# A change to a kernel

A Trainium2 kernel in raw Bass. Each change is traced through the code before it is run; then its result is given, and at the end why.

## The inputs

From the reference program:

~~~python
kernel_name = 'mk_dlrm_tower_d1_rec_r8_43e828'
~~~

The reference program's inputs, by name, type and shape:

~~~text
dense_ctx: float32 [512, 16]
ids: int32 [512, 39]
tbl_0: float32 [125000, 32]
tbl_1: float32 [1000, 32]
tbl_2: float32 [1250, 32]
tbl_3: float32 [12500, 32]
tbl_4: float32 [1250, 32]
tbl_5: float32 [12500, 32]
tbl_6: float32 [125000, 32]
tbl_7: float32 [1250, 32]
tbl_8: float32 [1250, 32]
tbl_9: float32 [12500, 32]
tbl_10: float32 [125000, 32]
tbl_11: float32 [125000, 32]
tbl_12: float32 [12500, 32]
tbl_13: float32 [1000, 32]
tbl_14: float32 [12500, 32]
tbl_15: float32 [125000, 32]
tbl_16: float32 [12500, 32]
tbl_17: float32 [12500, 32]
tbl_18: float32 [12500, 32]
tbl_19: float32 [1250, 32]
tbl_20: float32 [12500, 32]
tbl_21: float32 [12500, 32]
tbl_22: float32 [1250, 32]
tbl_23: float32 [125000, 32]
tbl_24: float32 [1000, 32]
tbl_25: float32 [12500, 32]
tbl_26: float32 [12500, 32]
tbl_27: float32 [1000, 32]
tbl_28: float32 [1000, 32]
tbl_29: float32 [12500, 32]
tbl_30: float32 [12500, 32]
tbl_31: float32 [1000, 32]
tbl_32: float32 [1000, 32]
tbl_33: float32 [1000, 32]
tbl_34: float32 [12500, 32]
tbl_35: float32 [1250, 32]
tbl_36: float32 [12500, 32]
tbl_37: float32 [12500, 32]
tbl_38: float32 [1250, 32]
W_top1: float32 [757, 512]
b_top1: float32 [512]
W_top2: float32 [512, 256]
b_top2: float32 [256]
W_top3: float32 [256, 1]
L0_rec_w: float32 [32, 741, 32]
~~~

## The kernel

This version passes the check below.

~~~python
import numpy as np
from contextlib import ExitStack
import concourse.bass as bass
import concourse.mybir as mybir
BATCH = 512
ITEMS = 39
DIM = 32
DENSE = 16
HIDDEN1 = 512
HIDDEN2 = 256
LANES = 128
QUAD = 4
BATCH_TILES = BATCH // LANES
BLOCKS = -(-ITEMS // QUAD)
LAST_BLOCK = BLOCKS - 1
LAST = ITEMS - 1
CHUNK_TILES = 16
STAGED = CHUNK_TILES // QUAD
WINDOW = 2 * DIM + QUAD
M1 = HIDDEN1 // LANES
M2 = HIDDEN2 // LANES
def pair_index(i, j):
    return i * (2 * ITEMS - i - 1) // 2 + j - i - 1
def mixed_of(n):
    return n // 2 if n < LAST_BLOCK else LAST_BLOCK // 2
def plan_tiles():
    lower_inside = [(3, {1: 1, 2: 2}), (0, {3: 3}), (1, {0: 0})]
    lower_mixed = (2, {0: 0, 1: 1})
    upper_inside = [(1, {0: 0, 3: 3}), (2, {1: 1}), (3, {2: 2})]
    upper_mixed = (0, {2: 2, 3: 3})
    def moved(n, one):
        return QUAD * n + one[0], {q: QUAD * n + i for q, i in one[1].items()}
    tiles = []
    for j in range(ITEMS):
        n = j // QUAD
        tiles += [(("block", b), [(j, {q: QUAD * b + q for q in range(QUAD)})]) for b in range(n)]
        if j % QUAD == QUAD - 1:
            upper = n % 2 or n == LAST_BLOCK - 1
            inside = upper_inside if upper else lower_inside
            tiles.append((("block", n), [moved(n, one) for one in inside]))
            if n % 2:
                tiles.append((("mixed", mixed_of(n)), [moved(n - 1, lower_mixed), moved(n, upper_mixed)]))
        elif j == LAST - 1:
            tiles.append((("mixed", mixed_of(n)), [moved(n, (1, {0: 0})), moved(n - 1, upper_mixed)]))
        elif j == LAST:
            tiles.append((("block", n), [moved(n, lower_mixed)]))
    return [t for k in range(0, len(tiles), 2) for t in sorted(tiles[k:k + 2], key=lambda t: factor_slot(t[0]))]
def factor_slot(factor):
    kind, k = factor
    return k if kind == "block" else BLOCKS + k % MIXED_SLOTS
MIXED_SLOTS = 2
MIXED = mixed_of(LAST_BLOCK) + 1
TILES = plan_tiles()
N_TILES = len(TILES)
PASSES = [(s, j, pairs) for s, (factor, passes) in enumerate(TILES) for j, pairs in passes]
UNITS = N_TILES // 2
ROUNDS = -(-N_TILES // QUAD)
W_CHUNKS = -(-len(PASSES) // CHUNK_TILES)
W_SLOTS = 2
CHUNK_ROUNDS = DIM // QUAD
Z_CHUNKS = -(-ROUNDS // CHUNK_ROUNDS)
Z_LAST_ROUND = [min(CHUNK_ROUNDS * (c + 1), ROUNDS) - 1 for c in range(Z_CHUNKS)]
DENSE_HALF = DENSE // 2
DENSE_ROW = DIM - DENSE_HALF
assert N_TILES % QUAD == 2 and QUAD * (ROUNDS - 1) <= DIM * (Z_CHUNKS - 1) + DENSE_ROW
PRODUCT_SLOTS = 4
SPLIT_SLOTS = 3
SPLITS_PER_PAIR = 4
assert {tuple(sorted((i, j))) for s, j, pairs in PASSES for i in pairs.values()} == {
    (i, j) for j in range(ITEMS) for i in range(j)}
def units_before(c):
    return PASSES[min(CHUNK_TILES * (c + 1), len(PASSES)) - 1][0] // 2 + 1
def z_place(s):
    r = s // QUAD
    return r // CHUNK_ROUNDS, s % QUAD, QUAD * (r % CHUNK_ROUNDS)
def first_round(wanted):
    return min(s for s, t in enumerate(TILES) if wanted(t)) // QUAD
def plan_turns():
    early, late = [[] for _ in range(ROUNDS)], [[] for _ in range(ROUNDS)]
    pairs = [(j, j + 1) for j in range(0, LAST - 2, 2)] + [(LAST - 2,), (LAST - 1,), (LAST,)]
    for pair in pairs:
        use = first_round(lambda t: any(j in pair for j, _ in t[1]))
        early[max(use - 1, 0)].append(("items", pair))
    for n in range(BLOCKS):
        use = first_round(lambda t: t[0] == ("block", n) or t[0] == ("mixed", mixed_of(n)) and n * QUAD in
                          [i - i % QUAD for _, p in t[1] for i in p.values()])
        late[max(use - 1, 0)].append(("block", n))
    return early, late
EARLY_TURNS, LATE_TURNS = plan_turns()
TURN_ORDER = [t for r in range(ROUNDS) for t in EARLY_TURNS[r] + LATE_TURNS[r]]
TURN_INDEX = {t: k for k, t in enumerate(TURN_ORDER)}
ITEM_TURN = {j: TURN_INDEX[t] for t in TURN_ORDER if t[0] == "items" for j in t[1]}
ITEM_PAIRS = [t[1] for t in TURN_ORDER if t[0] == "items"]
LAST_TURN_ROUND = max(r for r in range(ROUNDS) if EARLY_TURNS[r] or LATE_TURNS[r])
MIXED_UNIT = {t[0][1]: s // 2 for s, t in enumerate(TILES) if t[0][0] == "mixed"}
def plan_fillers():
    fillers, queue = [None] * ROUNDS, []
    for r in range(ROUNDS):
        if r - 2 in Z_LAST_ROUND[:-1]:
            queue += [(m, Z_LAST_ROUND.index(r - 2)) for m in range(2)]
        if r == LAST_TURN_ROUND + 1:
            assert r - 2 >= Z_LAST_ROUND[-2]
            queue += [(2, c) for c in range(Z_CHUNKS - 1)]
        if queue and not LATE_TURNS[r]:
            fillers[r] = queue.pop(0)
    return fillers, queue
FILLERS, UNFILLED = plan_fillers()
def build(nc, dense_t, ids, tables, w_tiles, w1, b1, w2, b2, w3, identity, summing, placing, out):
    f32 = mybir.dt.float32
    f32r = mybir.dt.float32r
    ALU = mybir.AluOpType
    ACT = mybir.ActivationFunctionType
    with ExitStack() as stack:
        def sbuf(name, shape, dtype=f32):
            return stack.enter_context(nc.sbuf_tensor(name, shape, dtype))
        def psum(name, shape):
            return stack.enter_context(nc.psum_tensor(name, shape, f32))
        def sem(name):
            return stack.enter_context(nc.semaphore(name))
        ids_sb = sbuf("ids_sb", [LANES, BATCH_TILES, ITEMS], mybir.dt.int32)
        identity_sb = sbuf("identity_sb", [LANES, LANES])
        identity_r = sbuf("identity_r", [LANES, LANES], f32r)
        summing_sb = sbuf("summing_sb", [LANES, WINDOW])
        placing_sb = sbuf("placing_sb", [DENSE, 2, DIM])
        dense_sb = sbuf("dense_sb", [DENSE, BATCH])
        rows_sb = sbuf("rows_sb", [LANES, BLOCKS, BATCH_TILES, QUAD, DIM])
        split_sb = sbuf("split_sb", [LANES, SPLIT_SLOTS, BATCH_TILES, 2, 2, DIM], f32r)
        stack_sb = sbuf("stack_sb", [LANES, ITEMS, BATCH], f32r)
        factor_sb = sbuf("factor_sb", [LANES, BLOCKS + MIXED_SLOTS, BATCH])
        w_raw = sbuf("w_raw", [LANES, 2, STAGED * LANES])
        w_head = sbuf("w_head", [LANES, 2, STAGED * LANES], f32r)
        w_rest = sbuf("w_rest", [LANES, 2, STAGED * LANES], f32r)
        w_parts = nc.dram_tensor("w_parts", (2, W_CHUNKS, LANES, STAGED * LANES), f32).ap()
        w_sb = sbuf("w_sb", [LANES, W_SLOTS, CHUNK_TILES, LANES], f32r)
        product_sb = sbuf("product_sb", [LANES, PRODUCT_SLOTS, 2, BATCH])
        z_sb = sbuf("z_sb", [LANES, Z_CHUNKS, BATCH])
        w1_sb = sbuf("w1_sb", [LANES, Z_CHUNKS, HIDDEN1])
        w2_sb = sbuf("w2_sb", [LANES, M1, HIDDEN2])
        w3_sb = sbuf("w3_sb", [LANES, M2])
        b1_sb = sbuf("b1_sb", [LANES, M1])
        b2_sb = sbuf("b2_sb", [LANES, M2])
        y_sb = sbuf("y_sb", [1, BATCH])
        rows_flat = rows_sb[:].rearrange("p n t q d -> p (n t q d)")
        hidden1_sb = rows_flat[:, 0:M1 * BATCH].rearrange("p (m b) -> p m b", m=M1)
        hidden2_sb = rows_flat[:, M1 * BATCH:(M1 + M2) * BATCH].rearrange("p (m b) -> p m b", m=M2)
        u_ps = psum("u_ps", [LANES, 4, BATCH])
        z_ps = psum("z_ps", [LANES, BATCH])
        turn_ps = psum("turn_ps", [LANES, BATCH])
        hidden_ps = psum("hidden_ps", [LANES, 2, BATCH])
        ending = 2 * ((UNITS - 1) % 2)
        free = 2 - ending
        hidden1_ps = [hidden_ps[:, 0, :], hidden_ps[:, 1, :], turn_ps[:], u_ps[:, free, :]]
        hidden2_ps = [u_ps[:, free + 1, :], u_ps[:, ending, :]]
        y_ps = u_ps[0:1, ending + 1, :]
        ids_loaded = sem("ids_loaded")
        constants_loaded = sem("constants_loaded")
        identity_rounded = sem("identity_rounded")
        tail_loaded = sem("tail_loaded")
        gathered = [sem(f"gathered_{j}") for j in range(ITEMS)]
        heads_cut = sem("heads_cut")
        rests_cut = sem("rests_cut")
        turned = sem("turned")
        lifted = sem("lifted")
        mixed_made = sem("mixed_made")
        w_loaded = [sem(f"w_loaded_{s}") for s in range(2)]
        w_heads_cut = sem("w_heads_cut")
        w_rests_cut = sem("w_rests_cut")
        w_stored = [sem(f"w_stored_{s}") for s in range(2)]
        w_spread = [sem(f"w_spread_{s}") for s in range(W_SLOTS)]
        u_made = sem("u_made")
        multiplied = sem("multiplied")
        summed = sem("summed")
        z_kept = sem("z_kept")
        last_block_cleared = sem("last_block_cleared")
        hidden1_made = sem("hidden1_made")
        hidden1_kept = sem("hidden1_kept")
        hidden2_made = sem("hidden2_made")
        hidden2_kept = sem("hidden2_kept")
        y_made = sem("y_made")
        y_kept = sem("y_kept")
        stored = sem("stored")
        TAIL_LOADS = 7 * 16
        block = stack.enter_context(nc.Block())
        def w_chunks_before(turn):
            p = ITEM_PAIRS.index(turn[1])
            first = W_SLOTS + SPLITS_PER_PAIR * (p - 1)
            return range(min(first, W_CHUNKS) if p else 0, min(first + SPLITS_PER_PAIR, W_CHUNKS))
        def pair_rows(pair):
            q = pair[0] % QUAD
            return rows_sb[:, pair[0] // QUAD, :, q:q + len(pair), :]
        @block.gpsimd
        def _(pool):
            pool.wait_ge(ids_loaded, 16)
            for j in range(ITEMS):
                for t in range(BATCH_TILES):
                    pool.indirect_dma_start(
                        rows_sb[:, j // QUAD, t, j % QUAD, :], None, tables[j],
                        bass.IndirectOffsetOnAxis(ap=ids_sb[:, t, j:j + 1], axis=0),
                    ).then_inc(gathered[j], 16)
        @block.sync
        def _(sp):
            sp.dma_start(ids_sb[:], ids.rearrange("(t p) f -> p t f", p=LANES)).then_inc(ids_loaded, 16)
            for c in range(2):
                sp.dma_start(w_raw[:, c, :], w_tiles[c]).then_inc(w_loaded[c], 16)
            sp.dma_start(identity_sb[:], identity).then_inc(constants_loaded, 16)
            sp.dma_start(summing_sb[:], summing).then_inc(constants_loaded, 16)
            def store_parts(c):
                sp.wait_ge(w_heads_cut, c + 1)
                sp.dma_start(w_parts[0, c], w_head[:, c % 2, :].bitcast(f32)).then_inc(w_stored[c % 2], 16)
                sp.wait_ge(w_rests_cut, c + 1)
                sp.dma_start(w_parts[1, c], w_rest[:, c % 2, :].bitcast(f32)).then_inc(w_stored[c % 2], 16)
                if c + 2 < W_CHUNKS:
                    sp.dma_start(w_raw[:, c % 2, :], w_tiles[c + 2]).then_inc(w_loaded[c % 2], 16)
            def spread(c):
                sp.wait_ge(w_stored[c % 2], 32 * (c // 2 + 1))
                if c >= W_SLOTS:
                    sp.wait_ge(u_made, units_before(c - W_SLOTS))
                for copy in range(QUAD):
                    sp.dma_start(
                        w_sb[DIM * copy:DIM * (copy + 1), c % W_SLOTS, :, :].bitcast(f32)
                        .rearrange("a (g t) m -> a g (t m)", g=QUAD),
                        w_parts[copy // 2, c].rearrange("(g a) m -> a g m", g=QUAD),
                    ).then_inc(w_spread[c % W_SLOTS], 16)
            for c in range(W_SLOTS):
                store_parts(c)
            for c in range(W_SLOTS):
                spread(c)
            for c in range(W_SLOTS, W_CHUNKS):
                store_parts(c)
            sp.dma_start(w1_sb[:], w1.rearrange("c p n -> p c n")).then_inc(tail_loaded, 16)
            sp.dma_start(w2_sb[:], w2.rearrange("(m p) n -> p m n", p=LANES)).then_inc(tail_loaded, 16)
            sp.dma_start(w3_sb[:], w3).then_inc(tail_loaded, 16)
            sp.dma_start(b1_sb[:], b1).then_inc(tail_loaded, 16)
            sp.dma_start(b2_sb[:], b2).then_inc(tail_loaded, 16)
            sp.dma_start(dense_sb[:], dense_t).then_inc(tail_loaded, 16)
            sp.dma_start(placing_sb[:], placing).then_inc(tail_loaded, 16)
            for c in range(W_SLOTS, W_CHUNKS):
                spread(c)
            sp.wait_ge(y_kept, 1)
            sp.dma_start(out, y_sb[:]).then_inc(stored, 16)
            sp.wait_ge(stored, 16)
        @block.scalar
        def _(act):
            def cut_w_heads(c):
                act.wait_ge(w_loaded[c % 2], 16 * (c // 2 + 1))
                if c >= 2:
                    act.wait_ge(w_stored[c % 2], 32 * (c // 2))
                act.activation(w_head[:, c % 2, :], w_raw[:, c % 2, :], ACT.Copy).then_inc(w_heads_cut, 1)
            def cut_item_heads(turn):
                pair = turn[1]
                p = ITEM_PAIRS.index(pair)
                if p >= SPLIT_SLOTS:
                    act.wait_ge(turned, TURN_INDEX["items", ITEM_PAIRS[p - SPLIT_SLOTS]] + 1)
                for j in pair:
                    act.wait_ge(gathered[j], 16 * BATCH_TILES)
                act.activation(split_sb[:, p % SPLIT_SLOTS, :, 0:len(pair), 0, :], pair_rows(pair),
                               ACT.Copy).then_inc(heads_cut, 1)
            def lift(turn):
                kind, k = turn
                act.wait_ge(turned, TURN_INDEX[turn] + 1)
                if kind == "items":
                    for i, j in enumerate(k):
                        for low in (0, 2 * DIM):
                            last = act.activation(stack_sb[low:low + 2 * DIM, j, :],
                                                  turn_ps[2 * DIM * i:2 * DIM * (i + 1), :], ACT.Copy)
                    last.then_inc(lifted, 1)
                elif k < LAST_BLOCK:
                    act.activation(factor_sb[:, k, :], turn_ps[:], ACT.Copy).then_inc(lifted, 1)
                else:
                    act.activation(factor_sb[0:2 * DIM, k, :], turn_ps[0:2 * DIM, :],
                                   ACT.Copy).then_inc(lifted, 1)
            def mix(m):
                lower, upper = (2 * m, 2 * m + 1) if 2 * m + 1 < LAST_BLOCK else (LAST_BLOCK, 2 * m)
                act.wait_ge(lifted, max(TURN_INDEX["block", n] for n in (lower, upper)) + 1)
                if m >= MIXED_SLOTS:
                    act.wait_ge(multiplied, MIXED_UNIT[m - MIXED_SLOTS] + 1)
                for low, n in ((0, lower), (2 * DIM, upper)):
                    last = act.activation(factor_sb[low:low + 2 * DIM, factor_slot(("mixed", m)), :],
                                          factor_sb[low:low + 2 * DIM, n, :], ACT.Copy)
                last.then_inc(mixed_made, 1)
            def keep_z(c):
                act.wait_ge(summed, Z_LAST_ROUND[c] + 1)
                act.activation(z_sb[:, c, :], z_ps[:], ACT.Copy).then_inc(z_kept, 1)
            act.wait_ge(constants_loaded, 32)
            act.activation(identity_r[:], identity_sb[:], ACT.Copy).then_inc(identity_rounded, 1)
            for turn in EARLY_TURNS[0]:
                for c in w_chunks_before(turn):
                    cut_w_heads(c)
                cut_item_heads(turn)
                lift(turn)
            for r in range(ROUNDS):
                if r:
                    for turn in EARLY_TURNS[r]:
                        lift(turn)
                for turn in EARLY_TURNS[r + 1] if r + 1 < ROUNDS else []:
                    for c in w_chunks_before(turn):
                        cut_w_heads(c)
                    cut_item_heads(turn)
                for turn in LATE_TURNS[r]:
                    lift(turn)
                    if turn[1] % 2:
                        mix(mixed_of(turn[1]))
                if r - 1 in Z_LAST_ROUND:
                    keep_z(Z_LAST_ROUND.index(r - 1))
            keep_z(Z_CHUNKS - 1)
            act.wait_ge(tail_loaded, TAIL_LOADS)
            for m in range(M1):
                act.wait_ge(hidden1_made, m + 1)
                act.activation(hidden1_sb[:, m, :], hidden1_ps[m], ACT.Relu,
                               bias=b1_sb[:, m:m + 1]).then_inc(hidden1_kept, 1)
            for m in range(M2):
                act.wait_ge(hidden2_made, m + 1)
                act.activation(hidden2_sb[:, m, :], hidden2_ps[m], ACT.Relu,
                               bias=b2_sb[:, m:m + 1]).then_inc(hidden2_kept, 1)
            act.wait_ge(y_made, 1)
            act.activation(y_sb[:], y_ps, ACT.Copy).then_inc(y_kept, 1)
        @block.vector
        def _(dve):
            dve.memset(factor_sb[2 * DIM:LANES, LAST_BLOCK, :], 0.0).then_inc(last_block_cleared, 1)
            def cut_w_rests(c):
                dve.wait_ge(w_heads_cut, c + 1)
                dve.tensor_tensor(w_rest[:, c % 2, :], w_raw[:, c % 2, :], w_head[:, c % 2, :].bitcast(f32),
                                  ALU.subtract).then_inc(w_rests_cut, 1)
            def cut_item_rests(turn):
                p, pair = ITEM_PAIRS.index(turn[1]), turn[1]
                slot = split_sb[:, p % SPLIT_SLOTS, :, 0:len(pair)]
                dve.wait_ge(heads_cut, p + 1)
                dve.tensor_tensor(slot[:, :, :, 1, :], pair_rows(pair), slot[:, :, :, 0, :].bitcast(f32),
                                  ALU.subtract).then_inc(rests_cut, 1)
            def multiply(k):
                factors = [TILES[s][0] for s in (2 * k, 2 * k + 1)]
                low, high = (factor_slot(f) for f in factors)
                if low == high:
                    factor = factor_sb[:, low:low + 1, :].broadcast_to([LANES, 2, BATCH])
                else:
                    factor = factor_sb[:, low:high + 1:high - low, :]
                dve.wait_ge(u_made, k + 1)
                for f in factors:
                    if f[0] == "block":
                        dve.wait_ge(lifted, TURN_INDEX[f] + 1)
                    else:
                        dve.wait_ge(mixed_made, f[1] + 1)
                    if f == ("block", LAST_BLOCK):
                        dve.wait_ge(last_block_cleared, 1)
                if k >= PRODUCT_SLOTS:
                    dve.wait_ge(summed, (k - PRODUCT_SLOTS) // 2 + 1)
                half = 2 * (k % 2)
                dve.tensor_tensor(product_sb[:, k % PRODUCT_SLOTS, :, :], u_ps[:, half:half + 2, :],
                                  factor, ALU.mult).then_inc(multiplied, 1)
            for turn in EARLY_TURNS[0]:
                for c in w_chunks_before(turn):
                    cut_w_rests(c)
                cut_item_rests(turn)
            for r in range(ROUNDS):
                multiply(2 * r)
                for turn in EARLY_TURNS[r + 1] if r + 1 < ROUNDS else []:
                    for c in w_chunks_before(turn):
                        cut_w_rests(c)
                    cut_item_rests(turn)
                if 2 * r + 1 < UNITS:
                    multiply(2 * r + 1)
        @block.tensor
        def _(pe):
            def turn(what):
                kind, k = what
                pe.wait_ge(lifted, TURN_INDEX[what])
                if kind == "items":
                    pe.wait_ge(rests_cut, ITEM_PAIRS.index(k) + 1)
                    for t in range(BATCH_TILES):
                        source = split_sb[:, ITEM_PAIRS.index(k) % SPLIT_SLOTS, t, 0:len(k)]
                        last = nc.tensor.matmul(turn_ps[0:2 * DIM * len(k), LANES * t:LANES * (t + 1)],
                                                source.rearrange("p i h d -> p (i h d)"), identity_r[:],
                                                start=True, stop=True)
                else:
                    items = QUAD if k < LAST_BLOCK else 2
                    for j in range(QUAD * k, QUAD * k + items):
                        pe.wait_ge(gathered[j], 16 * BATCH_TILES)
                    for t in range(BATCH_TILES):
                        last = nc.tensor.transpose(turn_ps[0:items * DIM, LANES * t:LANES * (t + 1)],
                                                   rows_sb[:, k, t, 0:items, :].rearrange("p q d -> p (q d)"),
                                                   identity_sb[:])
                last.then_inc(turned, 1)
            first_pass = [0]
            for _, passes in TILES:
                first_pass.append(first_pass[-1] + len(passes))
            def contract(k):
                if k >= 2:
                    pe.wait_ge(multiplied, k - 1)
                for s in (2 * k, 2 * k + 1):
                    passes = TILES[s][1]
                    for n, (j, _) in enumerate(passes):
                        c, slot = divmod(first_pass[s] + n, CHUNK_TILES)
                        if slot == 0:
                            pe.wait_ge(w_spread[c % W_SLOTS], 16 * QUAD * (c // W_SLOTS + 1))
                        pe.wait_ge(lifted, ITEM_TURN[j] + 1)
                        last = nc.tensor.matmul(u_ps[:, s % 4, :], w_sb[:, c % W_SLOTS, slot, :],
                                                stack_sb[:, j, :],
                                                start=n == 0, stop=n == len(passes) - 1)
                last.then_inc(u_made, 1)
            def place_dense():
                pe.wait_ge(tail_loaded, TAIL_LOADS)
                pe.wait_ge(z_kept, Z_CHUNKS - 1)
                for half in range(2):
                    group = QUAD - 2 + half
                    nc.tensor.matmul(z_ps[DIM * group:DIM * (group + 1), :], placing_sb[:, half, :], dense_sb[:],
                                     start=True, stop=False, tile_position=(0, DIM * group))
            def add_up(r):
                tiles = range(QUAD * r, min(QUAD * (r + 1), N_TILES))
                pe.wait_ge(multiplied, tiles[-1] // 2 + 1)
                for s in tiles:
                    chunk, group, row = z_place(s)
                    if row == 0 and chunk:
                        pe.wait_ge(z_kept, chunk)
                    dense = chunk == Z_CHUNKS - 1 and group >= QUAD - 2
                    last = nc.tensor.matmul(
                        z_ps[DIM * group:DIM * (group + 1), :],
                        summing_sb[:, DIM - row:2 * DIM - row],
                        product_sb[:, (s // 2) % PRODUCT_SLOTS, s % 2, :],
                        start=row == 0 and not dense, stop=s + QUAD >= N_TILES or z_place(s + QUAD)[0] > chunk,
                        tile_position=(0, DIM * group))
                last.then_inc(summed, 1)
            def layer1(m, c):
                pe.wait_ge(z_kept, c + 1)
                if m == 2:
                    pe.wait_ge(lifted, len(TURN_ORDER))
                last = nc.tensor.matmul(hidden1_ps[m], w1_sb[:, c, LANES * m:LANES * (m + 1)], z_sb[:, c, :],
                                        start=c == 0, stop=c == Z_CHUNKS - 1)
                if c == Z_CHUNKS - 1:
                    last.then_inc(hidden1_made, 1)
            pe.wait_ge(constants_loaded, 32)
            pe.wait_ge(identity_rounded, 1)
            for r in range(ROUNDS):
                for what in EARLY_TURNS[r]:
                    turn(what)
                contract(2 * r)
                for what in LATE_TURNS[r]:
                    turn(what)
                if FILLERS[r]:
                    layer1(*FILLERS[r])
                if 2 * r + 1 < UNITS:
                    contract(2 * r + 1)
                if r - 2 == Z_LAST_ROUND[-2]:
                    place_dense()
                if r:
                    add_up(r - 1)
            pe.wait_ge(multiplied, UNITS - 1)
            layer1(3, 0)
            add_up(ROUNDS - 1)
            for m, c in UNFILLED:
                layer1(m, c)
            for c in range(1, Z_CHUNKS - 1):
                layer1(3, c)
            for m in range(M1):
                layer1(m, Z_CHUNKS - 1)
            for m in range(M1):
                pe.wait_ge(hidden1_kept, m + 1)
                for n in range(M2):
                    last = nc.tensor.matmul(hidden2_ps[n], w2_sb[:, m, LANES * n:LANES * (n + 1)],
                                            hidden1_sb[:, m, :], start=m == 0, stop=m == M1 - 1)
                    if m == M1 - 1:
                        last.then_inc(hidden2_made, 1)
            for n in range(M2):
                pe.wait_ge(hidden2_kept, n + 1)
                last = nc.tensor.matmul(y_ps, w3_sb[:, n:n + 1], hidden2_sb[:, n, :],
                                        start=n == 0, stop=n == M2 - 1)
            last.then_inc(y_made, 1)
def lay_out_w(w):
    flat = np.zeros((DIM, W_CHUNKS * CHUNK_TILES, QUAD, DIM), w.dtype)
    for k, (s, j, pairs) in enumerate(PASSES):
        for q, i in pairs.items():
            flat[:, k, q, :] = w[:, pair_index(i, j), :] if i < j else w[:, pair_index(j, i), :].T
    flat = flat.reshape(DIM, W_CHUNKS, QUAD, STAGED * LANES)
    return np.ascontiguousarray(flat.transpose(1, 2, 0, 3).reshape(W_CHUNKS, LANES, STAGED * LANES))
def lay_out_w1(w1):
    rows = np.zeros((Z_CHUNKS, LANES, HIDDEN1), w1.dtype)
    for s, j, pairs in PASSES:
        chunk, group, row = z_place(s)
        for q, i in pairs.items():
            rows[chunk, DIM * group + row + q] = w1[pair_index(min(i, j), max(i, j))]
    for half in range(2):
        start = DIM * (QUAD - 2 + half) + DENSE_ROW
        rows[-1, start:start + DENSE_HALF] = w1[ITEMS * (ITEMS - 1) // 2 + DENSE_HALF * half:][:DENSE_HALF]
    return rows
def kernel(**inputs):
    import concourse.bacc as bacc
    from concourse.bass_utils import run_bass_kernel_spmd
    given = {k: np.asarray(v) for k, v in inputs.items()}
    summing = np.zeros((LANES, WINDOW), np.float32)
    for q in range(QUAD):
        summing[DIM * q:DIM * (q + 1), DIM + q] = 1.0
    placing = np.zeros((DENSE, 2, DIM), np.float32)
    for k in range(DENSE):
        placing[k, k // DENSE_HALF, DENSE_ROW + k % DENSE_HALF] = 1.0
    arrays = {
        "dense_t": np.ascontiguousarray(given["dense_ctx"].T),
        "ids": given["ids"],
        "w_tiles": lay_out_w(given["L0_rec_w"]),
        "w1": lay_out_w1(given["W_top1"]),
        "b1": np.ascontiguousarray(given["b_top1"].reshape(M1, LANES).T),
        "w2": given["W_top2"],
        "b2": np.ascontiguousarray(given["b_top2"].reshape(M2, LANES).T),
        "w3": np.ascontiguousarray(given["W_top3"].reshape(M2, LANES).T),
        "identity": np.eye(LANES, dtype=np.float32),
        "summing": summing,
        "placing": placing,
    }
    arrays.update({f"tbl_{j}": given[f"tbl_{j}"] for j in range(ITEMS)})
    nc = bacc.Bacc("TRN2", target_bir_lowering=False, num_devices=1)
    aps = {name: nc.dram_tensor(f"in_{name}", a.shape, mybir.dt.from_np(a.dtype), kind="ExternalInput").ap()
           for name, a in arrays.items()}
    out = nc.dram_tensor("out_y", (1, BATCH), mybir.dt.float32, kind="ExternalOutput").ap()
    tables = [aps.pop(f"tbl_{j}") for j in range(ITEMS)]
    build(nc, tables=tables, out=out, **aps)
    run = run_bass_kernel_spmd(nc, [{f"in_{name}": a for name, a in arrays.items()}], core_ids=[0])
    return run.results[0]["out_y"].reshape(BATCH, 1)
~~~

## The check

Each version is built for the chip and then run in the instruction-level simulator with its race detector on. The run must end, and the outputs must be finite and agree with the reference within bounds. A version can fail by a data race, a semaphore race, a deadlock, NaN or inf, wrong values, a read of memory that it has not written, or a refusal by the build. The simulator fills memory that was never written with NaN and refuses most reads of bytes that still belong to an earlier tile.

## Change 1, to the kernel above

~~~diff
--- before.py
+++ after.py
@@ -65,6 +65,15 @@
 assert N_TILES % QUAD == 2 and QUAD * (ROUNDS - 1) <= DIM * (Z_CHUNKS - 1) + DENSE_ROW
 PRODUCT_SLOTS = 4
 SPLIT_SLOTS = 3
+LOOKED_UP = 2 * QUAD
+SHORT_ROWS = 1000
+TABLE_CHUNKS = 8
+CHUNK_ROWS = SHORT_ROWS // TABLE_CHUNKS
+HALVES = 2
+HALF_CHUNKS = TABLE_CHUNKS // HALVES
+ONE_HOT_SLOTS = 2
+GATHERED_BLOCK = LOOKED_UP // QUAD
+assert CHUNK_ROWS <= LANES and CHUNK_ROWS * TABLE_CHUNKS == SHORT_ROWS
 SPLITS_PER_PAIR = 4
 assert {tuple(sorted((i, j))) for s, j, pairs in PASSES for i in pairs.values()} == {
     (i, j) for j in range(ITEMS) for i in range(j)}
@@ -81,7 +90,9 @@
     for pair in pairs:
         use = first_round(lambda t: any(j in pair for j, _ in t[1]))
         early[max(use - 1, 0)].append(("items", pair))
-    for n in range(BLOCKS):
+    for n in range(GATHERED_BLOCK):
+        early[0].insert(early[0].index(("items", (QUAD * n + 2, QUAD * n + 3))) + 1, ("block", n))
+    for n in range(GATHERED_BLOCK, BLOCKS):
         use = first_round(lambda t: t[0] == ("block", n) or t[0] == ("mixed", mixed_of(n)) and n * QUAD in
                           [i - i % QUAD for _, p in t[1] for i in p.values()])
         late[max(use - 1, 0)].append(("block", n))
@@ -105,7 +116,11 @@
             fillers[r] = queue.pop(0)
     return fillers, queue
 FILLERS, UNFILLED = plan_fillers()
-def build(nc, dense_t, ids, tables, w_tiles, w1, b1, w2, b2, w3, identity, summing, placing, out):
+def one_hot_index(pair, half, j):
+    return HALVES * pair[0] + 2 * half + j - pair[0]
+FIRST_PAIRS = sum(kind == "items" for kind, _ in EARLY_TURNS[0])
+def build(nc, order, dense_t, ids, short_ids, short_tables, table_rows, tables, w_tiles, w1, b1, w2, b2, w3,
+          identity, summing, placing, selecting, out):
     f32 = mybir.dt.float32
     f32r = mybir.dt.float32r
     ALU = mybir.AluOpType
@@ -123,7 +138,10 @@
         summing_sb = sbuf("summing_sb", [LANES, WINDOW])
         placing_sb = sbuf("placing_sb", [DENSE, 2, DIM])
         dense_sb = sbuf("dense_sb", [DENSE, BATCH])
-        rows_sb = sbuf("rows_sb", [LANES, BLOCKS, BATCH_TILES, QUAD, DIM])
+        selecting_sb = sbuf("selecting_sb", [2 * DIM, (2 * QUAD - 1) * DIM])
+        selecting_r = sbuf("selecting_r", [2 * DIM, (2 * QUAD - 1) * DIM], f32r)
+        table_rows_sb = sbuf("table_rows_sb", [CHUNK_ROWS, TABLE_CHUNKS])
+        rows_sb = sbuf("rows_sb", [LANES, BLOCKS - GATHERED_BLOCK, BATCH_TILES, QUAD, DIM])
         split_sb = sbuf("split_sb", [LANES, SPLIT_SLOTS, BATCH_TILES, 2, 2, DIM], f32r)
         stack_sb = sbuf("stack_sb", [LANES, ITEMS, BATCH], f32r)
         factor_sb = sbuf("factor_sb", [LANES, BLOCKS + MIXED_SLOTS, BATCH])
@@ -133,8 +151,17 @@
         w_parts = nc.dram_tensor("w_parts", (2, W_CHUNKS, LANES, STAGED * LANES), f32).ap()
         w_sb = sbuf("w_sb", [LANES, W_SLOTS, CHUNK_TILES, LANES], f32r)
         product_sb = sbuf("product_sb", [LANES, PRODUCT_SLOTS, 2, BATCH])
-        z_sb = sbuf("z_sb", [LANES, Z_CHUNKS, BATCH])
-        w1_sb = sbuf("w1_sb", [LANES, Z_CHUNKS, HIDDEN1])
+        z_w1_sb = sbuf("z_w1_sb", [LANES, 2 * Z_CHUNKS, BATCH])
+        z_sb = z_w1_sb[:, 0:Z_CHUNKS, :]
+        w1_sb = z_w1_sb[:, Z_CHUNKS:2 * Z_CHUNKS, :]
+        short_ids_sb = z_w1_sb[0:CHUNK_ROWS, 0:LOOKED_UP, :].bitcast(mybir.dt.int32)
+        short_raw = z_w1_sb[0:CHUNK_ROWS, LOOKED_UP:LOOKED_UP + LOOKED_UP // 2, :].rearrange(
+            "p s (k c d) -> p (s k) c d", k=2, c=TABLE_CHUNKS)
+        short_split = stack_sb[0:CHUNK_ROWS, ITEMS - LOOKED_UP:ITEMS, :].rearrange(
+            "p s (c k) -> p s c k", c=TABLE_CHUNKS)
+        one_hot_at = ITEMS - LOOKED_UP - ONE_HOT_SLOTS * HALF_CHUNKS
+        one_hot_sb = stack_sb[0:CHUNK_ROWS, one_hot_at:ITEMS - LOOKED_UP, :].rearrange(
+            "p (s c) b -> p s c b", s=ONE_HOT_SLOTS)
         w2_sb = sbuf("w2_sb", [LANES, M1, HIDDEN2])
         w3_sb = sbuf("w3_sb", [LANES, M2])
         b1_sb = sbuf("b1_sb", [LANES, M1])
@@ -147,6 +174,7 @@
         z_ps = psum("z_ps", [LANES, BATCH])
         turn_ps = psum("turn_ps", [LANES, BATCH])
         hidden_ps = psum("hidden_ps", [LANES, 2, BATCH])
+        look_up_ps = [turn_ps[:], hidden_ps[:, 0, :]]
         ending = 2 * ((UNITS - 1) % 2)
         free = 2 - ending
         hidden1_ps = [hidden_ps[:, 0, :], hidden_ps[:, 1, :], turn_ps[:], u_ps[:, free, :]]
@@ -154,9 +182,14 @@
         y_ps = u_ps[0:1, ending + 1, :]
         ids_loaded = sem("ids_loaded")
         constants_loaded = sem("constants_loaded")
-        identity_rounded = sem("identity_rounded")
+        CONSTANT_LOADS = 4 * 16
+        constants_rounded = sem("constants_rounded")
+        short_tables_loaded = sem("short_tables_loaded")
+        short_ids_loaded = [sem(f"short_ids_loaded_{p}") for p in range(LOOKED_UP // 2)]
+        one_hots_made = sem("one_hots_made")
+        one_hots_used = sem("one_hots_used")
         tail_loaded = sem("tail_loaded")
-        gathered = [sem(f"gathered_{j}") for j in range(ITEMS)]
+        gathered = {j: sem(f"gathered_{j}") for j in range(LOOKED_UP, ITEMS)}
         heads_cut = sem("heads_cut")
         rests_cut = sem("rests_cut")
         turned = sem("turned")
@@ -187,23 +220,39 @@
             return range(min(first, W_CHUNKS) if p else 0, min(first + SPLITS_PER_PAIR, W_CHUNKS))
         def pair_rows(pair):
             q = pair[0] % QUAD
-            return rows_sb[:, pair[0] // QUAD, :, q:q + len(pair), :]
+            return rows_sb[:, pair[0] // QUAD - GATHERED_BLOCK, :, q:q + len(pair), :]
+        def looked_up(pair):
+            return pair[0] < LOOKED_UP
+        def split_slot(pair):
+            return split_sb[:, ITEM_PAIRS.index(pair) % SPLIT_SLOTS, :, 0:len(pair)]
         @block.gpsimd
         def _(pool):
             pool.wait_ge(ids_loaded, 16)
-            for j in range(ITEMS):
+            for j in range(LOOKED_UP, ITEMS):
                 for t in range(BATCH_TILES):
                     pool.indirect_dma_start(
-                        rows_sb[:, j // QUAD, t, j % QUAD, :], None, tables[j],
-                        bass.IndirectOffsetOnAxis(ap=ids_sb[:, t, j:j + 1], axis=0),
+                        rows_sb[:, j // QUAD - GATHERED_BLOCK, t, j % QUAD, :], None, tables[j],
+                        bass.IndirectOffsetOnAxis(ap=ids_sb[:, t, order[j]:order[j] + 1], axis=0),
                     ).then_inc(gathered[j], 16)
         @block.sync
         def _(sp):
             sp.dma_start(ids_sb[:], ids.rearrange("(t p) f -> p t f", p=LANES)).then_inc(ids_loaded, 16)
+            def load_short_ids(p):
+                sp.dma_start(short_ids_sb[:, 2 * p:2 * p + 2, :],
+                             short_ids[2 * p:2 * p + 2, :].partition_broadcast(CHUNK_ROWS)
+                             ).then_inc(short_ids_loaded[p], 16)
+            load_short_ids(0)
+            sp.dma_start(table_rows_sb[:], table_rows).then_inc(constants_loaded, 16)
+            sp.dma_start(short_raw, short_tables.rearrange("s (p c) d -> p s c d", c=TABLE_CHUNKS)
+                         ).then_inc(short_tables_loaded, 16)
+            load_short_ids(1)
+            sp.dma_start(identity_sb[:], identity).then_inc(constants_loaded, 16)
+            sp.dma_start(selecting_sb[:], selecting).then_inc(constants_loaded, 16)
+            sp.dma_start(summing_sb[:], summing).then_inc(constants_loaded, 16)
+            for p in range(2, LOOKED_UP // 2):
+                load_short_ids(p)
             for c in range(2):
                 sp.dma_start(w_raw[:, c, :], w_tiles[c]).then_inc(w_loaded[c], 16)
-            sp.dma_start(identity_sb[:], identity).then_inc(constants_loaded, 16)
-            sp.dma_start(summing_sb[:], summing).then_inc(constants_loaded, 16)
             def store_parts(c):
                 sp.wait_ge(w_heads_cut, c + 1)
                 sp.dma_start(w_parts[0, c], w_head[:, c % 2, :].bitcast(f32)).then_inc(w_stored[c % 2], 16)
@@ -227,14 +276,16 @@
                 spread(c)
             for c in range(W_SLOTS, W_CHUNKS):
                 store_parts(c)
-            sp.dma_start(w1_sb[:], w1.rearrange("c p n -> p c n")).then_inc(tail_loaded, 16)
             sp.dma_start(w2_sb[:], w2.rearrange("(m p) n -> p m n", p=LANES)).then_inc(tail_loaded, 16)
             sp.dma_start(w3_sb[:], w3).then_inc(tail_loaded, 16)
             sp.dma_start(b1_sb[:], b1).then_inc(tail_loaded, 16)
             sp.dma_start(b2_sb[:], b2).then_inc(tail_loaded, 16)
             sp.dma_start(dense_sb[:], dense_t).then_inc(tail_loaded, 16)
             sp.dma_start(placing_sb[:], placing).then_inc(tail_loaded, 16)
-            for c in range(W_SLOTS, W_CHUNKS):
+            spread(W_SLOTS)
+            sp.wait_ge(one_hots_made, LOOKED_UP * HALVES)
+            sp.dma_start(w1_sb, w1.rearrange("c p n -> p c n")).then_inc(tail_loaded, 16)
+            for c in range(W_SLOTS + 1, W_CHUNKS):
                 spread(c)
             sp.wait_ge(y_kept, 1)
             sp.dma_start(out, y_sb[:]).then_inc(stored, 16)
@@ -249,16 +300,24 @@
             def cut_item_heads(turn):
                 pair = turn[1]
                 p = ITEM_PAIRS.index(pair)
-                if p >= SPLIT_SLOTS:
+                if looked_up(pair):
+                    act.wait_ge(short_tables_loaded, 16)
+                    act.activation(short_split[:, pair[0]:pair[-1] + 1, :, 0:DIM],
+                                   short_raw[:, pair[0]:pair[-1] + 1], ACT.Copy).then_inc(heads_cut, 1)
+                    return
+                if p >= LOOKED_UP // 2 + SPLIT_SLOTS:
                     act.wait_ge(turned, TURN_INDEX["items", ITEM_PAIRS[p - SPLIT_SLOTS]] + 1)
                 for j in pair:
                     act.wait_ge(gathered[j], 16 * BATCH_TILES)
-                act.activation(split_sb[:, p % SPLIT_SLOTS, :, 0:len(pair), 0, :], pair_rows(pair),
-                               ACT.Copy).then_inc(heads_cut, 1)
+                act.activation(split_slot(pair)[:, :, :, 0, :], pair_rows(pair), ACT.Copy).then_inc(heads_cut, 1)
             def lift(turn):
                 kind, k = turn
                 act.wait_ge(turned, TURN_INDEX[turn] + 1)
-                if kind == "items":
+                if kind == "items" and looked_up(k):
+                    for i, j in enumerate(k):
+                        last = act.activation(stack_sb[:, j, :], look_up_ps[i], ACT.Copy)
+                    last.then_inc(lifted, 1)
+                elif kind == "items":
                     for i, j in enumerate(k):
                         for low in (0, 2 * DIM):
                             last = act.activation(stack_sb[low:low + 2 * DIM, j, :],
@@ -281,13 +340,23 @@
             def keep_z(c):
                 act.wait_ge(summed, Z_LAST_ROUND[c] + 1)
                 act.activation(z_sb[:, c, :], z_ps[:], ACT.Copy).then_inc(z_kept, 1)
-            act.wait_ge(constants_loaded, 32)
-            act.activation(identity_r[:], identity_sb[:], ACT.Copy).then_inc(identity_rounded, 1)
+            def lift_and_mix(turn):
+                lift(turn)
+                if turn[0] == "block" and turn[1] % 2:
+                    mix(mixed_of(turn[1]))
+            cut_item_heads(("items", ITEM_PAIRS[0]))
+            act.wait_ge(constants_loaded, CONSTANT_LOADS)
+            act.activation(identity_r[:], identity_sb[:], ACT.Copy).then_inc(constants_rounded, 1)
+            act.activation(selecting_r[:], selecting_sb[:], ACT.Copy).then_inc(constants_rounded, 1)
+            cut_item_heads(("items", ITEM_PAIRS[1]))
             for turn in EARLY_TURNS[0]:
-                for c in w_chunks_before(turn):
-                    cut_w_heads(c)
-                cut_item_heads(turn)
-                lift(turn)
+                if turn[0] == "items":
+                    for c in w_chunks_before(turn):
+                        cut_w_heads(c)
+                    p = ITEM_PAIRS.index(turn[1])
+                    if p + 2 < FIRST_PAIRS:
+                        cut_item_heads(("items", ITEM_PAIRS[p + 2]))
+                lift_and_mix(turn)
             for r in range(ROUNDS):
                 if r:
                     for turn in EARLY_TURNS[r]:
@@ -297,9 +366,7 @@
                         cut_w_heads(c)
                     cut_item_heads(turn)
                 for turn in LATE_TURNS[r]:
-                    lift(turn)
-                    if turn[1] % 2:
-                        mix(mixed_of(turn[1]))
+                    lift_and_mix(turn)
                 if r - 1 in Z_LAST_ROUND:
                     keep_z(Z_LAST_ROUND.index(r - 1))
             keep_z(Z_CHUNKS - 1)
@@ -323,8 +390,13 @@
                                   ALU.subtract).then_inc(w_rests_cut, 1)
             def cut_item_rests(turn):
                 p, pair = ITEM_PAIRS.index(turn[1]), turn[1]
-                slot = split_sb[:, p % SPLIT_SLOTS, :, 0:len(pair)]
                 dve.wait_ge(heads_cut, p + 1)
+                if looked_up(pair):
+                    part = short_split[:, pair[0]:pair[-1] + 1]
+                    dve.tensor_tensor(part[:, :, :, DIM:2 * DIM], short_raw[:, pair[0]:pair[-1] + 1],
+                                      part[:, :, :, 0:DIM].bitcast(f32), ALU.subtract).then_inc(rests_cut, 1)
+                    return
+                slot = split_slot(pair)
                 dve.tensor_tensor(slot[:, :, :, 1, :], pair_rows(pair), slot[:, :, :, 0, :].bitcast(f32),
                                   ALU.subtract).then_inc(rests_cut, 1)
             def multiply(k):
@@ -347,10 +419,30 @@
                 half = 2 * (k % 2)
                 dve.tensor_tensor(product_sb[:, k % PRODUCT_SLOTS, :, :], u_ps[:, half:half + 2, :],
                                   factor, ALU.mult).then_inc(multiplied, 1)
+            def make_one_hots(pair):
+                dve.wait_ge(short_ids_loaded[ITEM_PAIRS.index(pair)], 16)
+                for half in range(HALVES):
+                    for j in pair:
+                        n = one_hot_index(pair, half, j)
+                        before = n - ONE_HOT_SLOTS
+                        p, place = divmod(before, 2 * HALVES)
+                        if before >= 0 and place < 2 * HALVES - 1:
+                            dve.wait_ge(one_hots_used, (2 * HALVES - 1) * p + place + 1)
+                        elif before >= 0:
+                            dve.wait_ge(turned, TURN_INDEX["items", ITEM_PAIRS[p]] + 1)
+                        for k in range(HALF_CHUNKS):
+                            c = HALF_CHUNKS * half + k
+                            last = dve.tensor_scalar(one_hot_sb[:, n % ONE_HOT_SLOTS, k, :], short_ids_sb[:, j, :],
+                                                     table_rows_sb[:, c:c + 1], None, ALU.is_equal)
+                        last.then_inc(one_hots_made, 1)
+            dve.wait_ge(constants_loaded, CONSTANT_LOADS)
             for turn in EARLY_TURNS[0]:
-                for c in w_chunks_before(turn):
-                    cut_w_rests(c)
-                cut_item_rests(turn)
+                if turn[0] == "items":
+                    cut_item_rests(turn)
+                    if looked_up(turn[1]):
+                        make_one_hots(turn[1])
+                    for c in w_chunks_before(turn):
+                        cut_w_rests(c)
             for r in range(ROUNDS):
                 multiply(2 * r)
                 for turn in EARLY_TURNS[r + 1] if r + 1 < ROUNDS else []:
@@ -364,20 +456,41 @@
             def turn(what):
                 kind, k = what
                 pe.wait_ge(lifted, TURN_INDEX[what])
-                if kind == "items":
+                if kind == "items" and looked_up(k):
+                    pe.wait_ge(rests_cut, ITEM_PAIRS.index(k) + 1)
+                    for half in range(HALVES):
+                        for i, j in enumerate(k):
+                            n = one_hot_index(k, half, j)
+                            pe.wait_ge(one_hots_made, n + 1)
+                            for m in range(HALF_CHUNKS):
+                                c = HALF_CHUNKS * half + m
+                                last = nc.tensor.matmul(
+                                    look_up_ps[i],
+                                    short_split[:, j, c:c + 1, :].broadcast_to([CHUNK_ROWS, 2, 2 * DIM]),
+                                    one_hot_sb[:, n % ONE_HOT_SLOTS, m, :],
+                                    start=c == 0, stop=c == TABLE_CHUNKS - 1)
+                            if (half, i) != (HALVES - 1, 1):
+                                last.then_inc(one_hots_used, 1)
+                elif kind == "items":
                     pe.wait_ge(rests_cut, ITEM_PAIRS.index(k) + 1)
                     for t in range(BATCH_TILES):
-                        source = split_sb[:, ITEM_PAIRS.index(k) % SPLIT_SLOTS, t, 0:len(k)]
+                        source = split_slot(k)[:, t]
                         last = nc.tensor.matmul(turn_ps[0:2 * DIM * len(k), LANES * t:LANES * (t + 1)],
                                                 source.rearrange("p i h d -> p (i h d)"), identity_r[:],
                                                 start=True, stop=True)
+                elif k < GATHERED_BLOCK:
+                    pe.wait_ge(lifted, max(ITEM_TURN[j] for j in range(QUAD * k, QUAD * (k + 1))) + 1)
+                    for q in range(QUAD):
+                        last = nc.tensor.matmul(turn_ps[:], selecting_r[:, DIM * (QUAD - 1 - q):DIM * (2 * QUAD - 1 - q)],
+                                                stack_sb[0:2 * DIM, QUAD * k + q, :],
+                                                start=q == 0, stop=q == QUAD - 1)
                 else:
                     items = QUAD if k < LAST_BLOCK else 2
                     for j in range(QUAD * k, QUAD * k + items):
                         pe.wait_ge(gathered[j], 16 * BATCH_TILES)
                     for t in range(BATCH_TILES):
                         last = nc.tensor.transpose(turn_ps[0:items * DIM, LANES * t:LANES * (t + 1)],
-                                                   rows_sb[:, k, t, 0:items, :].rearrange("p q d -> p (q d)"),
+                                                   rows_sb[:, k - GATHERED_BLOCK, t, 0:items, :].rearrange("p q d -> p (q d)"),
                                                    identity_sb[:])
                 last.then_inc(turned, 1)
             first_pass = [0]
@@ -427,8 +540,8 @@
                                         start=c == 0, stop=c == Z_CHUNKS - 1)
                 if c == Z_CHUNKS - 1:
                     last.then_inc(hidden1_made, 1)
-            pe.wait_ge(constants_loaded, 32)
-            pe.wait_ge(identity_rounded, 1)
+            pe.wait_ge(constants_loaded, CONSTANT_LOADS)
+            pe.wait_ge(constants_rounded, 2)
             for r in range(ROUNDS):
                 for what in EARLY_TURNS[r]:
                     turn(what)
@@ -464,19 +577,22 @@
                 last = nc.tensor.matmul(y_ps, w3_sb[:, n:n + 1], hidden2_sb[:, n, :],
                                         start=n == 0, stop=n == M2 - 1)
             last.then_inc(y_made, 1)
-def lay_out_w(w):
+def pair_of(order, i, j):
+    return pair_index(min(order[i], order[j]), max(order[i], order[j])), order[i] < order[j]
+def lay_out_w(w, order):
     flat = np.zeros((DIM, W_CHUNKS * CHUNK_TILES, QUAD, DIM), w.dtype)
     for k, (s, j, pairs) in enumerate(PASSES):
         for q, i in pairs.items():
-            flat[:, k, q, :] = w[:, pair_index(i, j), :] if i < j else w[:, pair_index(j, i), :].T
+            index, earlier = pair_of(order, i, j)
+            flat[:, k, q, :] = w[:, index, :] if earlier else w[:, index, :].T
     flat = flat.reshape(DIM, W_CHUNKS, QUAD, STAGED * LANES)
     return np.ascontiguousarray(flat.transpose(1, 2, 0, 3).reshape(W_CHUNKS, LANES, STAGED * LANES))
-def lay_out_w1(w1):
+def lay_out_w1(w1, order):
     rows = np.zeros((Z_CHUNKS, LANES, HIDDEN1), w1.dtype)
     for s, j, pairs in PASSES:
         chunk, group, row = z_place(s)
         for q, i in pairs.items():
-            rows[chunk, DIM * group + row + q] = w1[pair_index(min(i, j), max(i, j))]
+            rows[chunk, DIM * group + row + q] = w1[pair_of(order, i, j)[0]]
     for half in range(2):
         start = DIM * (QUAD - 2 + half) + DENSE_ROW
         rows[-1, start:start + DENSE_HALF] = w1[ITEMS * (ITEMS - 1) // 2 + DENSE_HALF * half:][:DENSE_HALF]
@@ -485,6 +601,12 @@
     import concourse.bacc as bacc
     from concourse.bass_utils import run_bass_kernel_spmd
     given = {k: np.asarray(v) for k, v in inputs.items()}
+    order = sorted(range(ITEMS), key=lambda f: given[f"tbl_{f}"].shape[0])
+    short = order[:LOOKED_UP]
+    assert all(given[f"tbl_{f}"].shape[0] == SHORT_ROWS for f in short)
+    selecting = np.zeros((2 * DIM, (2 * QUAD - 1) * DIM), np.float32)
+    for part in range(2):
+        selecting[DIM * part:DIM * (part + 1), DIM * (QUAD - 1):DIM * QUAD] = np.eye(DIM)
     summing = np.zeros((LANES, WINDOW), np.float32)
     for q in range(QUAD):
         summing[DIM * q:DIM * (q + 1), DIM + q] = 1.0
@@ -494,8 +616,11 @@
     arrays = {
         "dense_t": np.ascontiguousarray(given["dense_ctx"].T),
         "ids": given["ids"],
-        "w_tiles": lay_out_w(given["L0_rec_w"]),
-        "w1": lay_out_w1(given["W_top1"]),
+        "short_ids": np.ascontiguousarray(given["ids"][:, short].T),
+        "short_tables": np.stack([given[f"tbl_{f}"] for f in short]),
+        "table_rows": np.arange(SHORT_ROWS, dtype=np.float32).reshape(CHUNK_ROWS, TABLE_CHUNKS),
+        "w_tiles": lay_out_w(given["L0_rec_w"], order),
+        "w1": lay_out_w1(given["W_top1"], order),
         "b1": np.ascontiguousarray(given["b_top1"].reshape(M1, LANES).T),
         "w2": given["W_top2"],
         "b2": np.ascontiguousarray(given["b_top2"].reshape(M2, LANES).T),
@@ -503,13 +628,14 @@
         "identity": np.eye(LANES, dtype=np.float32),
         "summing": summing,
         "placing": placing,
+        "selecting": selecting,
     }
-    arrays.update({f"tbl_{j}": given[f"tbl_{j}"] for j in range(ITEMS)})
+    arrays.update({f"tbl_{f}": given[f"tbl_{f}"] for f in order[LOOKED_UP:]})
     nc = bacc.Bacc("TRN2", target_bir_lowering=False, num_devices=1)
     aps = {name: nc.dram_tensor(f"in_{name}", a.shape, mybir.dt.from_np(a.dtype), kind="ExternalInput").ap()
            for name, a in arrays.items()}
     out = nc.dram_tensor("out_y", (1, BATCH), mybir.dt.float32, kind="ExternalOutput").ap()
-    tables = [aps.pop(f"tbl_{j}") for j in range(ITEMS)]
-    build(nc, tables=tables, out=out, **aps)
+    tables = {j: aps.pop(f"tbl_{order[j]}") for j in range(LOOKED_UP, ITEMS)}
+    build(nc, order=order, tables=tables, out=out, **aps)
     run = run_bass_kernel_spmd(nc, [{f"in_{name}": a for name, a in arrays.items()}], core_ids=[0])
     return run.results[0]["out_y"].reshape(BATCH, 1)
~~~

### Trace

1. Hunks in order.
- Constants: LOOKED_UP 8, TABLE_CHUNKS 8, CHUNK_ROWS 125, GATHERED_BLOCK 2.
- `plan_turns`: blocks 0 and 1 move into `early[0]`.
- Buffers: `selecting_sb`, `selecting_r` and `table_rows_sb` are added and `rows_sb` shrinks to 8 blocks. `z_w1_sb` holds z, w1, short ids and short tables. `stack_sb` slots 31..38 hold the split tables and slots 23..30 the one-hots. `look_up_ps` uses `turn_ps` and `hidden_ps[:, 0]`.
- Semaphores: `constants_rounded`, `short_tables_loaded`, `short_ids_loaded`, `one_hots_made`, `one_hots_used`; `gathered` becomes a dict.
- Pool: gathers only items 8..38.
- SP: loads reordered; the w1 load moves from before `spread(2)` to after it, behind a `one_hots_made` wait.
- ACT, DVE, PE: lookup branches for pairs 0..3, selecting matmuls for blocks 0 and 1.
- Host: `order`, with w, w1 and the tables permuted.

2. Plan numbers. Tiles: 171 block, 9 inside, 5 mixed, 1 last, so 186; ROUNDS 47, UNITS 93. Passes: 171+27+10+1 = 209, so W_CHUNKS 14. Z_CHUNKS 6, `Z_LAST_ROUND` = 7,15,23,31,39,46. `EARLY_TURNS[0]` = I0, I1, B0, I2, I3, B1, I4 (items 8,9), turn indices 0..6; FIRST_PAIRS 5.

3. Space. Before: 211104 bytes per partition, under about 208 KiB. Changes: rows -4096, selecting 2*896, table rows 32. The total is 208832. `rows_flat` now has 4096 elements and hidden1+hidden2 need 3072. Space closes.

4. Do views fit? `short_raw`: 4 slots*512 = 8 tables*8*32. `short_split`: 512 = 8*64. `one_hot_at` = 39-8-8 = 23, two slots of four. Tables: row 8p+c lies at [p,c], and `table_rows` reshaped (125,8) gives 8p+c. They match.

5. Values. The stationary operand is [head 32, rest 32] twice, so output partitions 0..63 and 64..127 both carry head, rest, as the old double lift gave. For blocks, the identity of `selecting` sits at columns 96..127; a window starting at 32*(3-q) puts it at 32q, and both 32-row parts add head and rest. Stack rows 0:64 hold exactly those. ids are integers below 1000; the Trainium skill says integer operands are converted to fp32, exact below 2^24. Right values.

6. Legality. The DVE rest cut has three free dims (pair, c, d) per operand, the limit of the tensor_tensor layout. Moving N is 512, one bank; K 125 starts at partition 0. A stationary step of 0 is plain in the access pattern. No refusal is shown.

7. One-hot ring and deadlock. n=2 waits `one_hots_used` 1, n=3 waits 2, n=4 waits 3, n=5 waits `turned` 1, n=6 waits used 4. PE gives used 1..3 in I0 and 4 after n=4 in I1, which needs `lifted` 1, given by ACT before its I1 work. n=8 waits used 6, n=9 `turned` 2, n=10 used 7, which needs PE in I2 with `lifted` 3 from B0. The last, n=15, waits `before`=13: p=3, place 1, used 11; PE has given it after n=13. Closes.

8. ACT against SP and DVE. In I1 ACT cuts w heads 2..5. c=4 needs `w_stored[0]` 64, so rests of chunk 2; DVE reaches them after I1 one-hots, which need only `lifted` 1. I2 chunks 6..9 and I3 chunks 10..13 follow the same pattern: I3 needs `lifted` 4, after I2's lift. Heads of I4 at p=2 need gathers only. No cycle. Split slots: p=4,5,6 take 1,2,0; p=7 waits for p=4's turn. Closes.

9. Overlays. One-hots and split tables are overwritten by lifts of items 23 and up, after `turned` counts beyond all lookups. Does w1's DMA overwrite ids or raw tables still read? `one_hots_made` 16 follows every DVE rest cut (each before its pair's one-hots), and those wait `heads_cut`. Closes. z slots are written after `summed` 8, long after. `hidden_ps[:, 0]` is read by lift before the `z_kept` that `layer1` waits for. Closes.

10. Who orders the w1 load before PE reads it? `tail_loaded` is waited for on PE only in `place_dense`, at r-2 == 39, r=41. But `layer1` for m = 0 waits only `pe.wait_ge(z_kept, c + 1)`. The first filler: r-2=7, r=9. Late turns: block 2 in round 2; block 3 first in tile 28, so round 6; block 4 first in tile 47, so round 10. `LATE_TURNS[9]` is empty, so `layer1(0, 0)` runs at r=9, between `contract(18)` and `contract(19)`.

11. What held it before? The w1 load preceded `spread(2)` on SP, and PE waited for chunk 2 at pass 32, before round 9. That orders w1 only if completion of a later DMA on the queue is credited to earlier ones. The Trainium skill's DMA page says completion is not FIFO per issuing engine; the passing version is nevertheless accepted, consistent either with that credit or with a detector satisfied by timing.

12. And now? w1 is after `spread(2)` and before `spread(3)`. PE waits for chunk 3 at pass 48. Passes in tiles 0..37: 38 plus inside tiles n=0..3 (+8) plus two mixed (+2) = 48, passes 0..47. Pair sorting stays within even pairs, so the set is unchanged. Pass 48 opens tile 38, in `contract(19)`, after the filler. Hence at `layer1(0, 0)` PE has waited on no DMA issued after w1. ACT and DVE wait on no spread either, so `z_kept` carries nothing. The read of `w1_sb[:, 0, 0:128]` is unordered with the DMA write, by queue order as well.

13. Counts: constants four loads, 64; tail 6+1 = 7 loads; both close. `mix(0)` waits `lifted` 6 after B1. Closes.

14. Weighing. Timing probably lands w1 before round 9, so values would be right, but nothing orders the write with the first filler's read: the old protection through chunk 2 is gone and chunk 3's wait comes one contraction too late. The forecast is a data race on w1; a timing-tolerant detector is the main way it passes.

Verdict before the run: it fails with a data race (chance of passing: 35 in 100).

### Result

The version was refused by the build.

~~~text
AssertionError: matmul: the stationary operand (lhsT) lowers to [[19968, 125], [0, 2], [1, 64]], which must be a [K, M] pattern with exactly one free dimension (got 3 dims including the partition dim); slice or rearrange lhsT so its free dims merge (the compiler back end: "RHS AP can only have one free dimension")
  line 639, in kernel: build(nc, order=order, tables=tables, out=out, **aps)
  line 454, in build: @block.tensor
  line 547, in _: turn(what)
  line 467, in turn: last = nc.tensor.matmul(
~~~

## Trying a fix

The build refuses the lookup matmul in `turn`. Its `lhsT` is `short_split[:, j, c:c + 1, :].broadcast_to([CHUNK_ROWS, 2, 2 * DIM])`: 125 partitions, then [0, 2] and [1, 64]. A step of 0 cannot merge with the unit step, so two free dims remain where one is allowed. Step 6 of the trace passed this line wrongly. The repair must still fill both 64-partition halves of each stack slot. A plain 64-column operand with two ACT copies, as the gathered pairs use, needs no further space; the other stationary operands merge to one free dim. Behind this stands the w1 race of steps 10 to 12, which the refusal hid: `layer1` must wait for `tail_loaded`, whose seven loads SP issues before `spread(3)`.

~~~diff
--- before.py
+++ after.py
@@ -316,5 +316,7 @@
                 if kind == "items" and looked_up(k):
                     for i, j in enumerate(k):
-                        last = act.activation(stack_sb[:, j, :], look_up_ps[i], ACT.Copy)
+                        for low in (0, 2 * DIM):
+                            last = act.activation(stack_sb[low:low + 2 * DIM, j, :],
+                                                  look_up_ps[i][0:2 * DIM, :], ACT.Copy)
                     last.then_inc(lifted, 1)
                 elif kind == "items":
@@ -466,6 +468,6 @@
                                 c = HALF_CHUNKS * half + m
                                 last = nc.tensor.matmul(
-                                    look_up_ps[i],
-                                    short_split[:, j, c:c + 1, :].broadcast_to([CHUNK_ROWS, 2, 2 * DIM]),
+                                    look_up_ps[i][0:2 * DIM, :],
+                                    short_split[:, j, c, :],
                                     one_hot_sb[:, n % ONE_HOT_SLOTS, m, :],
                                     start=c == 0, stop=c == TABLE_CHUNKS - 1)
@@ -534,4 +536,5 @@
                 last.then_inc(summed, 1)
             def layer1(m, c):
+                pe.wait_ge(tail_loaded, TAIL_LOADS)
                 pe.wait_ge(z_kept, c + 1)
                 if m == 2:
~~~

The stationary operand becomes [125, 64], and both halves of a stack slot get head and rest from PSUM partitions 0 to 63. Only the last copy raises `lifted`, so counts hold. The new wait in `layer1` cannot deadlock: SP needs only chunk 0's contractions, the 16 one-hots and earlier cuts to issue all seven tail loads. No space is added. The main risk is a further refusal or race in code the build had not reached. Chance of passing: 77 in 100.

The patched version passed the check.

The pass confirms that both edits together satisfy the check; the patched version was not run on a chip. The patch cures the refusal, with duplication moved to ACT: four copies per lookup lift instead of two. The `layer1` wait was not tested alone, so the race stays argued from code. It also awaits six loads that `layer1` does not read; a semaphore of its own for w1 would be narrower. "as the gathered pairs use" fits the two copies; a gathered pair's operand has 128 columns.

## Why change 1 failed

The deciding rule comes from the message: a matmul's `lhsT` may have one free dimension beside its partitions. Before the change, `source.rearrange("p i h d -> p (i h d)")` gave one merged run, and ACT wrote each item's two halves. For w1, the load came before `spread(2)`, whose count PE awaited before round 9; the Trainium skill's DMA page says that an increment lands after every earlier write from its engine.

On a chip. The build refuses this version, so no program exists and nothing reaches a chip.

The trace in hindsight. Step 6 went wrong: "A stationary step of 0 is plain in the access pattern." It checked K, N and the start partition but assumed that any pattern was allowed for `lhsT`. Step 5 had already described the operand as head and rest twice, so its step and count list could have been written down. The kernel's other stationary operands all reduce to one run, which should have raised the question. The forecast of a data race was therefore not what the run showed.

The counts of steps 10 to 12 hold: passes 0 to 47 fill tiles 0 to 37, and chunk 3 is first waited for in `contract(19)`. The race was not run, since the build stopped first. The patched version does not have it, because `layer1` begins with `pe.wait_ge(tail_loaded, TAIL_LOADS)`, and that count includes the w1 load. The space sum of 208832 bytes also recounts correctly.

Step 11 left the old order of w1 open. By the DMA page's rule for the number of engines, the 128-partition w1 load and the 32-partition copies of `spread(2)` each use 16, so every engine that writes w1 later posts an increment for chunk 2.

To carry over. When a change gives a matmul a broadcast or multi-dimensional stationary operand, write out its [step, count] list and check that the free dimensions merge into one; a step of 0 with a count above 1 beside a unit-step run does not.
